# A change to a kernel

A Trainium2 kernel in raw Bass. Each change is traced through the code before it is run; then its result is given, and at the end why.

## The inputs

The reference program's inputs, by name, type and shape:

~~~text
x: float32 [4, 256, 256]
ctx_1024: float32 [4, 256, 128]
g_xattn: float32 [1]
g_ffn: float32 [1]
L0_xattn_in_proj_w: float32 [256, 128]
L0_xattn_conv_w: float32 [256, 4]
L0_xattn_conv_b: float32 [256]
L0_xattn_x_proj_w: float32 [40, 256]
L0_xattn_dt_proj_w: float32 [256, 8]
L0_xattn_dt_proj_b: float32 [256]
L0_xattn_A_log: float32 [256, 16]
L0_xattn_D: float32 [256]
L0_ffn_w_gate: float32 [1024, 256]
L0_ffn_w_up: float32 [1024, 256]
L0_ffn_w_down: float32 [256, 1024]
~~~

## The kernel

This version passes the check below. Parts that the changes do not touch are left out, as marked.

~~~python
import math
from contextlib import ExitStack
import concourse.bass as bass
from concourse import mybir
F32 = mybir.dt.float32
BF16 = mybir.dt.bfloat16
ALU = mybir.AluOpType
ACT = mybir.ActivationFunctionType
AX = mybir.AxisListType
P = 128
B, L, E = 4, 256, 256
DM, DS, DR, DC = 128, 16, 8, 4
I = 1024
HALF = E // P
LC = L // P
NI = I // P
NB = 2
STEPS = DS // NB
DVE_DRIVES = 2
AHEAD = 4
RING = 4
STATES = 3
# ... lines 23 to 29 left out
class Chain:
    def __init__(self, sem, per_batch):
        self.sem, self.per_batch = sem, per_batch
    def begin(self, eng, batch):
        self.eng, self.base, self.count = eng, batch * self.per_batch, 0
        return self
    def __call__(self, ins):
        self.count += 1
        ins.then_inc(self.sem, 1)
        self.eng.wait_ge(self.sem, self.base + self.count)
    def end(self):
        assert self.count == self.per_batch, (self.count, self.per_batch)
def gated_ssm_ffn(nc, x, ctx_1024, g_xattn, g_ffn, in_proj_w, conv_w, conv_b, x_proj_w, dt_proj_w, dt_proj_b,
                  A_log, D, w_gate, w_up, w_down, ident, hadamard, out):
    stack = ExitStack()
    with stack:
        def sb(name, shape, dt=F32):
            return stack.enter_context(nc.sbuf_tensor(name, shape, dt))
        def sem(name):
            return stack.enter_context(nc.semaphore(name))
# ... lines 50 to 52 left out
        id32 = sb("id32", [P, P])
# ... lines 54 to 60 left out
        xpwT = sb("xpwT", [P, HALF, DT0 + DR])
# ... lines 62 to 83 left out
        szT = sb("szT", [P, LC, E])
        conv = sb("conv", [P, HALF, L])
        u = sb("u", [P, 3, HALF, L])
        bc3 = sb("bc3", [3 * 2 * DS, B, L], BF16)
        high = sb("high", [2 * 2 * DS, L], BF16)
        rest = sb("rest", [2 * 2 * DS, L])
# ... lines 90 to 93 left out
        spr = sb("spr", [P, HALF, L])
        spm = spa
# ... lines 96 to 104 stand in the diff
        st2 = sb("st2", [P, LC, 6])
        mv2 = sb("mv2", [P, LC, 2])
# ... lines 107 to 112 left out
        xn = sb("xn", [P, LC, E])
# ... lines 114 to 118 left out
        q = sb("q", [P, LC, E], BF16)
        qT = sb("qT", [P, HALF, L], BF16)
        wnat = sb("wnat", [P, 3, 2 * I])
# ... lines 122 to 127 stand in the diff
        wdn = sb("wdn", [P, 1])
        inter = wnat[:, 0].rearrange("p (t n) -> p t n", t=LC)
# ... lines 130 to 138 left out
        ot = sb("ot", [P, LC, E])
        BC, GP, UP = (stack.enter_context(nc.psum_tensor(n, [P, 2 * 512], F32)) for n in ("BC", "GP", "UP"))
        PB, PC = BC[:, 0:512], BC[:, 512:1024]
        PY = stack.enter_context(nc.psum_tensor("PY", [P, 512], F32))
        yg = PY[:].rearrange("p (c e) -> p c e", c=LC)
        X = stack.enter_context(nc.psum_tensor("X", [P, 512], F32))[:]
        bank4, bank5 = GP[:, 0:512], GP[:, 512:1024]
# ... lines 146 to 150 left out
        ld_consts, ld_ctx0, ld_inw, ld_taps, ld_small, ld_ctx, ld_x, ld_had, ld_gate = (
            sem(n) for n in ("ld_consts", "ld_ctx0", "ld_inw", "ld_taps", "ld_small", "ld_ctx", "ld_x", "ld_had",
                             "ld_gate"))
        ld_conv, ld_w = sem("ld_conv"), [sem(f"ld_w{i}") for i in range(3)]
        zeroed, consts, decay_zeroed = sem("zeroed"), sem("consts"), sem("decay_zeroed")
        pe_setup, act_setup, dve_setup = sem("pe_setup"), sem("act_setup"), sem("dve_setup")
        act_gate, dve_aneg, dve_consts = sem("act_gate"), sem("dve_aneg"), sem("dve_consts")
        dve_stat1, act_r1, dve_r1 = sem("dve_stat1"), sem("act_r1"), sem("dve_r1")
        wabs_done, pe_wsum, dve_winv, pool_wt, dve_wq, pe_wT, dve_wT = (
            sem(n) for n in ("wabs_done", "pe_wsum", "dve_winv", "pool_wt", "dve_wq", "pe_wT", "dve_wT"))
        act_tap, dve_conv, dve_drive = sem("act_tap"), sem("dve_conv"), sem("dve_drive")
        had_built, dve_fold, pool_fold_last = sem("had_built"), sem("dve_fold"), sem("pool_fold_last")
        pe_B, act_B, act_decay, pool_drive, dve_scan, pe_C, dve_prod, pe_acc = (
            sem(n) for n in ("pe_B", "act_B", "act_decay", "pool_drive", "dve_scan", "pe_C", "dve_prod", "pe_acc"))
        pe_xin, dve_inwk, act_conv, act_u, pe_xdbl, dve_split, act_dtlo, pe_draw = (
            sem(n) for n in ("pe_xin", "dve_inwk", "act_conv", "act_u", "pe_xdbl", "dve_split", "act_dtlo", "pe_draw"))
        act_spread, act_sp, delta_ready, du_ready, pool_zn, act_sz, pe_szT, act_szT, pe_y, dve_x2 = (
# ... lines 168 to 173 stand in the diff
            sem(n) for n in ("dve_stat2", "act_r2", "dve_q", "pe_qT", "dve_qT", "pe_gate", "pe_up", "act_sg", "dve_mul"))
        pool_fold, pe_tp, act_tp, pe_h, dve_sc, act_tq, dve_q2, pe_q2T, dve_q2T, pe_dn, dve_out = (
            sem(n) for n in ("pool_fold", "pe_tp", "act_tp", "pe_h", "dve_sc", "act_tq", "dve_q2", "pe_q2T", "dve_q2T",
                             "pe_dn", "dve_out"))
        stored = [sem(f"stored_{t}") for t in range(LC)]
        pool_front_link = Chain(sem("pool_front_link"), 4)
        dve_front_link = Chain(sem("dve_front_link"), 3)
        dve_once = sem("dve_once")
        act_r2_link = Chain(sem("act_r2_link"), 1)
        act_sp_link = Chain(sem("act_sp_link"), 1)
        pool_stage = sem("pool_stage")
        dve_split_link = Chain(sem("dve_split_link"), 1)
        dve_gs, dve_dq = sem("dve_gs"), sem("dve_dq")
        dve_ln_link = Chain(sem("dve_ln_link"), 6)
        dve_sc_link = Chain(sem("dve_sc_link"), 2)
# ... lines 189 to 194 stand in the diff
            return BC if (f, t) in ((B - 2, 1), (B - 1, 0)) else UP
        def q2_bank(f, t):
            return (bank4 if t == 0 else X) if f < B - 2 else (X if (f, t) == (B - 1, 1) else PY[:])
        def down_bank(f, t):
            return bank5 if f < B - 2 and t == 0 else q2_bank(f, t)
        def drives_before(m):
# ... lines 201 to 207 stand in the diff
            if part == 0:
                eng.wait_ge(act_sp, n + 1)
                link(ops.tensor_scalar(spm[:], spe[:], 1.0, 1.0, ALU.mult, ALU.add))
                link(ops.tensor_scalar(spm[:], spm[:], 1.0, -1.0, ALU.mult, ALU.add))
                link(ops.tensor_tensor(spm[:], spm[:], spe[:], ALU.subtract))
            if part == 1:
                eng.wait_ge(act_decay, STEPS * (n - 1))
                link(ops.tensor_tensor(spl[:], spl[:], spm[:], ALU.subtract))
                ops.tensor_tensor(delta[:, n % 2], spl[:], spr[:], ALU.add).then_inc(delta_ready, 1)
            if part == 2:
                du_of(n, eng, ops)
                link.end()
        def fold_last(t, eng, ops, cols, done):
            eng.wait_ge(dve_mul, LC * (B - 1) + t + 1)
            for i in range(FOLDS):
# ... lines 223 to 227 left out
                if i + 1 < FOLDS:
                    eng.wait_ge(done, FOLDS * t + i + 1)
        @block.sync
        def _(sp):
# ... lines 232 to 249 left out
            for b in range(B):
                for t in range(LC):
                    sp.wait_ge(dve_out, LC * b + t + 1)
# ... lines 253 to 256 left out
        def _(pe):
# ... lines 258 to 267 left out
            def setup_weights():
# ... lines 269 to 277 left out
                for k in range(DC):
                    for h in range(HALF):
                        last = nc.tensor.transpose(UP[:, E * k + P * h:E * k + P * (h + 1)], inwk[:, k, h], id32[:])
                last.then_inc(pe_setup, 1)
            def first_in_proj():
                pe.wait_ge(dve_setup, 2)
                for h in range(HALF):
                    last = nc.tensor.matmul(bank4[:, L * h:L * (h + 1)], inw0T[:, P * h:P * (h + 1)], ctxT[:, 0, :],
                                            start=True, stop=True)
                last.then_inc(pe_xin, 1)
            def setup_late():
                pe.wait_ge(ld_ctx, 16)
                pe.wait_ge(act_setup, 1)
                for b in range(1, B):
                    for c in range(LC):
                        at = (b - 1) * L + P * c
# ... lines 294 to 310 stand in the diff
                pe.wait_ge(act_high0, b + 1)
                if m >= 1:
# ... lines 313 to 315 left out
                for n in range(NB):
                    last = nc.tensor.matmul(PC[:, L * n:L * (n + 1)], row_pick(DS + NB * j + n), bc3[:, b, :],
                                            start=True, stop=True)
                last.then_inc(pe_C, 1)
            def row_pick(r):
                return sel[:, r:r + 1].to_broadcast([3 * 2 * DS, P])
            def accumulate(g):
                b, j = divmod(g, STEPS)
# ... lines 324 to 326 left out
                for h in range(HALF):
                    for n in range(NB):
                        for c in range(LC):
                            last = nc.tensor.matmul(PY[:, E * c + P * h:E * c + P * (h + 1)],
                                                    prod[:, g % RING, h, n, P * c:P * (c + 1)], id32[:],
# ... lines 332 to 334 left out
                if j == STEPS - 1:
                    pe.wait_ge(pool_diag, 1)
                    for h in range(HALF):
                        for c in range(LC):
                            last = nc.tensor.matmul(PY[:, E * c + P * h:E * c + P * (h + 1)],
# ... lines 340 to 343 left out
            def in_proj(n, halves=range(HALF)):
                if n == 1:
                    pe.wait_ge(act_setup, 4)
                    pe.wait_ge(dve_split, n)
# ... lines 348 to 354 stand in the diff
                    for d in range(DC):
                        last = nc.tensor.matmul(front_bank(n)[:, L * h + d:L * (h + 1)],
                                                inwT[:, DC - 1 - d, P * h:P * (h + 1)], ctxT[:, n, 0:L - d],
                                                start=(d == 0), stop=(d == DC - 1))
                if h == HALF - 1:
                    last.then_inc(pe_xin, 1)
            def x_dbl(n):
                pe.wait_ge(act_u, n + 1)
                if n == 0:
# ... lines 364 to 374 stand in the diff
                if n == 0:
                    pe.wait_ge(act_setup, 2)
# ... lines 377 to 382 stand in the diff
                last.then_inc(pe_draw, 1)
            def gate_T(k):
                pe.wait_ge(act_sz, k + 1)
                if k >= 1 and k + 1 < B:
                    pe.wait_ge(act_spread, k + 2)
                if k + 1 == B:
                    pe.wait_ge(dve_out, LC * (k - 2))
                for h in range(HALF):
                    for c in range(LC):
                        last = nc.tensor.transpose((bank5 if k == 0 else X)[:, E * c + P * h:E * c + P * (h + 1)],
                                                   sz[:, h, P * c:P * (c + 1)], id32[:])
                last.then_inc(pe_szT, 1)
            def tokens_T(f):
                pe.wait_ge(dve_q, f + 1)
                if f + 1 < B:
                    pe.wait_ge(act_szT, f + 2)
                else:
                    pe.wait_ge(dve_out, LC * (f - 1))
                for c in range(LC):
                    for h in range(HALF):
                        last = nc.tensor.transpose(X.bitcast(BF16)[:, L * h + P * c:L * h + P * (c + 1)],
                                                   q[:, c, P * h:P * (h + 1)], id16[:])
                last.then_inc(pe_qT, 1)
            def gate(f, t):
                pe.wait_ge(dve_qT, f + 1)
                if f == 0 and t == 0:
                    pe.wait_ge(dve_wT, 6)
                    pe.wait_ge(act_spread, 2)
                    pe.wait_ge(act_szT, 1)
                elif t == 0 and f < B - 1:
                    pe.wait_ge(dve_out, LC * (f - 1) + 1)
# ... lines 414 to 430 left out
            def inter_T(f, t):
# ... lines 432 to 439 left out
                for a in range(NI):
                    last = nc.tensor.transpose(GP[:, P * a:P * (a + 1)], src[:, t, P * a:P * (a + 1)], id32[:])
                last.then_inc(pe_tp, 1)
            def hadamard_mm(f, t):
                pe.wait_ge(act_tp, LC * f + t + 1)
# ... lines 445 to 451 stand in the diff
                elif f == B - 1:
                    pe.wait_ge(dve_mul, LC * f + 2)
                elif t == 0:
# ... lines 455 to 458 left out
                for a in range(NI):
                    if f < B - 1:
                        last = nc.tensor.matmul(dst[:, E * (a // 2):E * (a // 2 + 1)], hT[:, t, a, :],
                                                had2[:, a % 2].rearrange("p i c -> p (i c)"),
                                                start=(a % 2 == 0), stop=(a % 2 == 1))
                    else:
                        last = nc.tensor.matmul(dst[:, P * a:P * (a + 1)], hT[:, t, a, :], had2[:, 0, 0],
                                                start=True, stop=True)
                last.then_inc(pe_h, 1)
            def q2_T(f, t):
                pe.wait_ge(dve_q2, LC * f + t + 1)
                if f < B - 2 and t == 0:
# ... lines 471 to 478 stand in the diff
                    pe.wait_ge(dve_out, LC * f + t)
                else:
                    pe.wait_ge(dve_qT, B)
# ... lines 482 to 485 left out
            def down(f, t):
                pe.wait_ge(dve_q2T, LC * f + t + 1)
                for a in range(NI):
                    last = nc.tensor.matmul(down_bank(f, t)[:, 0:E], q2T[:, t, a, :], wdT[:, a, :],
                                            start=(a == 0), stop=(a == NI - 1))
                last.then_inc(pe_dn, 1)
# ... lines 492 to 495 left out
            def weight_T(i):
                m, part = divmod(i, 2)
                pe.wait_ge(dve_wq, m + 1)
                if i == 0:
                    pe.wait_ge(dve_winv, 1)
                if i >= 2:
                    pe.wait_ge(dve_wT, i - 1)
                bk = (bank7 if i % 2 == 0 else bank6).bitcast(BF16)
                for k in range(8):
                    if m < 2:
                        blk = wq[:, m].rearrange("p (a h c) -> p h a c", a=NI, h=HALF)[:, part, k, :]
                    else:
                        a, oh = 4 * part + k // 2, k % 2
                        blk = wq[:, m].rearrange("p (o a c) -> p o a c", o=HALF, a=NI)[:, oh, a, :]
                    last = nc.tensor.transpose(bk[:, P * k:P * (k + 1)], blk, id16[:])
                last.then_inc(pe_wT, 1)
            setup()
            first_in_proj()
            setup_weights()
            pe.wait_ge(dve_consts, 1)
            x_dbl(0)
            dt_proj(0)
# ... lines 518 to 529 stand in the diff
                for s in range(STEPS):
                    g = STEPS * k + s
                    if s == 2:
                        if old:
# ... lines 534 to 555 stand in the diff
                            gate_T(0)
                        if k >= 1:
                            gate_T(k)
                    if s == 2:
                        if old:
# ... lines 561 to 605 stand in the diff
            hadamard_mm(p, 0)
            inter_T(p, 1)
            tokens_T(f)
# ... lines 609 to 614 left out
            down(p, 0)
# ... lines 616 to 619 left out
            down(p, 1)
# ... lines 621 to 623 left out
            down(f, 0)
            down(f, 1)
        @block.scalar
        def _(act):
            def setup_loads():
                act.dma_start(id32[:], ident).then_inc(ld_consts, 16)
                act.dma_start(cw[:], conv_w.rearrange("(h p) k -> p h k", p=P)).then_inc(ld_taps, 16)
                act.dma_start(gates[:, 0:1], g_xattn.partition_broadcast(P)).then_inc(ld_gate, 16)
                act.dma_start(gates[:, 1:2], g_ffn.partition_broadcast(P)).then_inc(ld_gate, 16)
# ... lines 633 to 653 stand in the diff
                for h in range(HALF):
                    last = nc.scalar.activation(conv[:, h, :], X[:, L * h:L * (h + 1)], ACT.Identity, bias=cb[:, h:h + 1])
                last.then_inc(act_conv, 1)
            def silu_u(n):
                if n == 1:
                    act.wait_ge(pe_xin, n + 1)
                    for h in range(HALF):
                        last = nc.scalar.activation(u[:, n, h], bank4[:, L * h:L * (h + 1)], ACT.Silu, bias=cb[:, h:h + 1])
                    last.then_inc(act_u, 1)
                else:
                    act.wait_ge(act_conv, n - 1)
                    if n >= 3:
                        act.wait_ge(du_ready, n - 2)
                        act.wait_ge(pe_y, n - 2)
                    nc.scalar.activation(u[:, n % 3], conv[:], ACT.Silu, bias=zero_c[:]).then_inc(act_u, 1)
# ... lines 669 to 673 left out
            def high_pieces(n):
                act.wait_ge(pe_xdbl, n + 1)
                if n >= 1:
                    act.wait_ge(dve_split, n)
                nc.scalar.copy(high[:], front_bank(n)[0:2 * 2 * DS, 0:L]).then_inc(act_high, 1)
                nc.scalar.copy(bc3[4 * DS:6 * DS, n], front_bank(n)[4 * DS:6 * DS, 0:L]).then_inc(act_high0, 1)
            def dt_rows(n):
                act.wait_ge(pe_xdbl, n + 1)
                nc.scalar.copy(dtlo[DT0:DT0 + DR, :], front_bank(n)[DT0:DT0 + DR, 0:L]).then_inc(act_dtlo, 1)
            def softplus(n):
                link = act_sp_link.begin(act, n)
                act.wait_ge(pe_draw, n + 1)
                if n >= 1:
                    act.wait_ge(delta_ready, n)
                for h in range(HALF):
                    v = dt_bank(n)[:, L * h:L * (h + 1)]
                    nc.scalar.activation(spr[:, h], v, ACT.Relu, bias=dtb[:, h:h + 1])
                    last = nc.scalar.activation(spa[:, h], v, ACT.Abs, bias=dtb[:, h:h + 1])
                last.then_inc(act_spread, 1)
                act.wait_ge(act_spread, n + 1)
                link(nc.scalar.activation(spe[:], spa[:], ACT.Exp, bias=zero_c[:], scale=-1.0))
                nc.scalar.activation(spl[:], spe[:], ACT.Ln, bias=one_c[:]).then_inc(act_sp, 1)
                link.end()
# ... lines 697 to 723 left out
            def inter_out(f, t):
                act.wait_ge(pe_tp, LC * f + t + 1)
                nc.scalar.copy(hT[:, t].rearrange("p a c -> p (a c)"), GP[:]).then_inc(act_tp, 1)
# ... lines 727 to 742 left out
            for h in range(HALF):
                last = nc.scalar.activation(conv[:, h], bank4[:, L * h:L * (h + 1)], ACT.Identity, bias=cb[:, h:h + 1],
# ... lines 745 to 748 left out
            nc.scalar.copy(xpwT[:, :, 0:DT0].rearrange("p h (i k) -> p h i k", i=3),
                           xp[:, :, DR:DR + 2 * DS].unsqueeze(2).to_broadcast([P, HALF, 3, 2 * DS]))
            nc.scalar.copy(xpwT[:, :, DT0:DT0 + DR], xp[:, :, 0:DR]).then_inc(act_setup, 1)
            act.wait_ge(pe_setup, 4)
            nc.scalar.copy(dtwT[DT0:DT0 + DR, :], PB[DT0:DT0 + DR, 0:E]).then_inc(act_setup, 1)
            act.wait_ge(ld_gate, 16 * 3)
            nc.scalar.activation(tg[:], gates[:], ACT.Tanh, bias=zero_c[:]).then_inc(act_gate, 1)
            act.wait_ge(dve_conv, 2 * (DC - 1))
            nc.scalar.activation(u[:, 0], conv[:], ACT.Silu, bias=zero_c[:]).then_inc(act_u, 1)
# ... lines 758 to 763 stand in the diff
            softplus(0)
            copy_B(0)
            act.wait_ge(pe_setup, 6)
            nc.scalar.copy(ctxT[:, 1:3], PC.rearrange("p (b l) -> p b l", b=2))
            nc.scalar.copy(ctxT[:, 3], PY[:, 0:L]).then_inc(act_setup, 1)
# ... lines 769 to 771 left out
            nc.scalar.activation(r1[:], ln1[:], ACT.Exp, bias=zero_c[:], scale=-0.5).then_inc(act_r1, 1)
# ... lines 773 to 780 stand in the diff
                old, new, front = p >= 0, f >= 0, n < B
                for s in range(STEPS):
                    g = STEPS * k + s
                    if s == 0:
                        if new:
# ... lines 786 to 791 stand in the diff
                    if s == 2:
                        if k == 0:
                            dt_rows(1)
                            gate_out(0)
                        if new:
                            scale_tokens(f)
# ... lines 798 to 808 stand in the diff
                            for_silu()
# ... lines 810 to 815 stand in the diff
                            inter_out(p, 1)
                        if k >= 1:
                            gate_out(k)
                    if s == 3:
                        if k == 0:
                            softplus(1)
# ... lines 822 to 827 stand in the diff
                            silu_gate(f, 0)
                            silu_gate(f, 1)
                        if front:
# ... lines 831 to 834 left out
                    if s == 5:
                        if front:
                            dt_rows(n)
# ... lines 838 to 845 stand in the diff
            second_norm(f)
# ... lines 847 to 856 left out
        @block.gpsimd
# ... lines 858 to 871 stand in the diff
                if n >= 1:
                    pool.wait_ge(act_sz, n)
                for h in range(HALF):
                    i = HALF * n + h
                    last = nc.gpsimd.tensor_scalar(zn[:, h], xs[:, n, h], r1[:, i:i + 1], mr1[:, i:i + 1],
                                                   ALU.mult, ALU.add)
                last.then_inc(pool_zn, 1)
            def fold_tile(f, t, stage):
# ... lines 880 to 886 left out
                nc.gpsimd.tensor_tensor(dst[:, :, 0, :], src[:, :, 0, :], src[:, :, 1, :], ALU.add)
# ... lines 888 to 893 left out
            def build_hadamard():
# ... lines 895 to 898 left out
                nc.gpsimd.tensor_scalar(v[:, 3], had[:], -1.0, 1.0, ALU.mult, ALU.mult).then_inc(had_built, 1)
# ... lines 900 to 915 left out
            for k in range(B):
                p, f, n = k - 2, k - 1, k + 2
                old, new, front = p >= 0, f >= 0, n < B
                for s in range(STEPS):
# ... lines 920 to 955 left out
                    if s == 7:
                        if new:
# ... lines 958 to 962 left out
        def _(dve):
# ... lines 964 to 968 left out
            def newton(link, r, v, tmp):
# ... lines 970 to 986 stand in the diff
                        if d == 1:
# ... lines 988 to 990 left out
                        nc.vector.scalar_tensor_tensor(out=conv[:, h, d:L], in0=bank4[:, L * h:L * (h + 1) - d],
                                                       scalar=cw[:, h, DC - 1 - d:DC - d], in1=conv[:, h, d:L],
                                                       op0=ALU.mult, op1=ALU.add).then_inc(dve_conv, 1)
            def delta_on_vector(n):
                link = dve_front_link.begin(dve, n)
                dve.wait_ge(act_sp, n + 1)
                link(nc.vector.tensor_scalar(spm[:], spe[:], 1.0, None, ALU.add))
                link(nc.vector.scalar_tensor_tensor(out=spm[:], in0=spm[:], scalar=-1.0, in1=spe[:],
                                                    op0=ALU.add, op1=ALU.subtract))
                link(nc.vector.tensor_tensor(spl[:], spl[:], spm[:], ALU.subtract))
                nc.vector.tensor_tensor(delta[:, n], spl[:], spr[:], ALU.add).then_inc(delta_ready, 1)
                du_of(n, dve, nc.vector)
                link.end()
            def first_drive(m):
                dve.wait_ge(act_B, m + 1)
                dve.wait_ge(du_ready, 1)
                for h in range(HALF):
                    last = nc.vector.tensor_tensor(drive[:, m, h], du[:, 0, h, :].unsqueeze(1).to_broadcast([P, NB, L]),
# ... lines 1009 to 1015 stand in the diff
                nc.vector.tensor_tensor(
                    prod[:, g % RING].rearrange("p h n l -> p h (n l)"),
                    state[:, g % STATES].rearrange("p h n l -> p h (n l)"),
                    PC.unsqueeze(1).to_broadcast([P, HALF, NB * L]), ALU.mult).then_inc(dve_prod, 1)
            def split(n):
                link = dve_split_link.begin(dve, n)
                k = 2 * DS
                dve.wait_ge(act_high, n + 1)
                src = front_bank(n)
                nc.vector.tensor_tensor(bc3[0:2 * k, n], src[0:2 * k, 0:L], high[:], ALU.subtract)
                link(nc.vector.tensor_tensor(rest[k:2 * k], src[k:2 * k, 0:L], high[k:2 * k], ALU.subtract))
                nc.vector.tensor_tensor(bc3[k:2 * k, n], rest[k:2 * k], bc3[k:2 * k, n], ALU.subtract
                                        ).then_inc(dve_split, 1)
                link.end()
            def residual(f):
                dve.wait_ge(pe_y, f + 1)
                dve.wait_ge(act_szT, f + 1)
                nc.vector.tensor_tensor(yg, yg, szT[:], ALU.mult).then_inc(dve_yg, 1)
                dve.wait_ge(dve_yg, f + 1)
                nc.vector.tensor_tensor(x2[:, f % 2], yg, xs[:, f], ALU.add).then_inc(dve_x2, 1)
# ... lines 1036 to 1076 left out
            def tokens_out(f):
                dve.wait_ge(pe_qT, f + 1)
                nc.vector.tensor_scalar(qT[:], X.bitcast(BF16)[:, 0:HALF * L].rearrange("p (h l) -> p h l", h=HALF),
                                        -QB, None, ALU.max).then_inc(dve_qT, 1)
            def gate_times_up(f, t):
# ... lines 1082 to 1084 left out
                nc.vector.scalar_tensor_tensor(out=inter[:, t], in0=(GP, UP)[t][:], scalar=us[:, t:t + 1], in1=sg[:, t],
                                               op0=ALU.mult, op1=ALU.mult).then_inc(dve_mul, 1)
            def absmax2(f, t):
# ... lines 1088 to 1093 left out
                nc.vector.tensor_scalar(dq2[:, t:t + 1], a, wdn[:], None, ALU.mult).then_inc(dve_dq, 1)
# ... lines 1095 to 1102 left out
            def result(f, t):
# ... lines 1104 to 1107 left out
                nc.vector.scalar_tensor_tensor(out=ot[:, t], in0=down_bank(f, t)[:, 0:E], scalar=dq2[:, t:t + 1],
                                               in1=x2[:, f % 2, t], op0=ALU.mult, op1=ALU.add).then_inc(dve_out, 1)
# ... lines 1110 to 1146 left out
            nc.vector.tensor_copy(ctxT[:, 0], bank4[:, 0:L]).then_inc(dve_setup, 1)
            dve.wait_ge(pe_setup, 2)
            nc.vector.tensor_copy(inw0T, bank5[:, 0:E]).then_inc(dve_setup, 1)
            dve.wait_ge(ld_inw, 16)
            dve.wait_ge(ld_taps, 16)
            for k in range(DC):
                for h in range(HALF):
                    last = nc.vector.tensor_scalar(inwk[:, k, h], inw[:, h], cw[:, h, k:k + 1], None, ALU.mult)
# ... lines 1155 to 1159 left out
            dve.wait_ge(act_gate, 2)
            nc.vector.tensor_scalar(aneg[:], aneg[:], -1.0, None, ALU.mult).then_inc(dve_aneg, 1)
# ... lines 1162 to 1168 stand in the diff
            nc.vector.scalar_tensor_tensor(out=mr1[:], in0=mean1, scalar=-1.0, in1=r1[:],
                                           op0=ALU.mult, op1=ALU.mult).then_inc(dve_r1, 1)
            weight_abs(1)
            for k in range(B):
                p, f, n = k - 2, k - 1, k + 2
                old, new, front = p >= 0, f >= 0, n < B
                for s in range(STEPS):
                    g = STEPS * k + s
                    if s == 1:
                        if new:
                            stats2(f, dve_ln_link.begin(dve, f))
                    if s == 3:
# ... lines 1181 to 1193 stand in the diff
                    if s == 1:
                        if new:
                            second_rstd(f, dve_ln_link)
                    if s == 2:
                        if old:
                            round_down(p, 0)
                        if new:
                            token_scale(f, dve_ln_link)
                    if s == 3:
                        if k == 0:
                            weight_means()
                        if new:
                            round_tokens(f)
                        if old:
                            q2_out(p, 0)
                            absmax2(p, 1)
                    if s == 4:
                        if old:
                            result(p, 0)
# ... lines 1213 to 1219 stand in the diff
                            gate_times_up(f, 0)
                    if s == 7:
                        if k == 0:
                            weight_out(3)
                        if old:
                            result(p, 1)
                        if new:
# ... lines 1227 to 1233 stand in the diff
                        if k == 0:
                            weight_abs(2)
                    if s == 1:
                        if old:
                            absmax2(p, 0)
                    if s == 3:
                        if new:
# ... lines 1241 to 1304 left out
~~~

## The check

Each version is built for the chip and then run in the instruction-level simulator with its race detector on. The run must end, and the outputs must be finite and agree with the reference within bounds. A version can fail by a data race, a semaphore race, a deadlock, NaN or inf, wrong values, a read of memory that it has not written, or a refusal by the build. The simulator fills memory that was never written with NaN and refuses most reads of bytes that still belong to an earlier tile. The race detector takes semaphore waits and drains, with what follows from them, as order. Queue order serves between TensorE's matmuls and transposes, except in the row-tile case below; on another engine it does not order a compute instruction's write after an earlier compute instruction's read, whatever the distance. It also counts as data races, when nothing orders them, two engines on one PSUM bank and 32-partition quadrant, reads included; two matmuls from different row tiles of one tiling mode into one bank and quadrant; and two Pool instructions in which different Q7 cores both read or both write the same 16 partitions, the cores being counted from each operand's start partition. A wait on an engine's compute instruction covers its earlier compute instructions. Most reads of SBUF or PSUM bytes last written under another tensor's name are refused, padding included.

## Change 1, to the kernel above

~~~diff
--- before.py
+++ after.py
@@ -96,9 +96,11 @@
         delta = sb("delta", [P, 2, HALF, L])
         du = sb("du", [P, 2, HALF, L])
         diag = sb("diag", [P, HALF, P])
-        Bs = sb("Bs", [P, RING, NB, L])
+        Bs = sb("Bs", [P, DVE_DRIVES, NB, L])
+        BT = sb("BT", [P, 2, LC, DS])
+        duT = sb("duT", [P, 2, LC, E])
+        driveT = sb("driveT", [P, RING, LC, NB, E])
         decay = sb("decay", [P, RING, HALF, NB, L])
-        drive = sb("drive", [P, RING, HALF, NB, L])
         state = sb("state", [P, STATES, HALF, NB, L])
         prod = sb("prod", [P, RING, HALF, NB, L])
         x2 = sb("x2", [P, 2, LC, E])
@@ -122,6 +124,7 @@
         wq = sb("wq", [P, 3, 2 * I], BF16)
         wT = sb("wT", [P, 3, 2 * I], BF16)
         hT = sb("hT", [P, LC, NI, P])
+        drive = hT.rearrange("p t a c -> p (t a c)").rearrange("p (m h n l) -> p m h n l", m=DVE_DRIVES, h=HALF, n=NB)
         wsum = sb("wsum", [P, 3])
         wmean = sb("wmean", [P, 3])
         winv = sb("winv", [P, 3])
@@ -168,6 +171,8 @@
             sem(n) for n in ("act_spread", "act_sp", "delta_ready", "du_ready", "pool_zn", "act_sz", "pe_szT", "act_szT",
                              "pe_y", "dve_x2"))
         dve_yg = sem("dve_yg")
+        pe_drive, act_BT, pe_duT, act_duT = (
+            sem(n) for n in ("pe_drive", "act_BT", "pe_duT", "act_duT"))
         act_high, act_high0, pool_diag = sem("act_high"), sem("act_high0"), sem("pool_diag")
         dve_r2, act_xn, dve_ainv, act_xr = (sem(n) for n in ("dve_r2", "act_xn", "dve_ainv", "act_xr"))
         dve_stat2, act_r2, dve_q, pe_qT, dve_qT, pe_gate, pe_up, act_sg, dve_mul = (
@@ -189,6 +194,10 @@
         block = stack.enter_context(nc.Block())
         def front_bank(n):
             return bank4 if n < 2 else X
+        def BT_part(n):
+            return front_bank(n)[:, L:L + LC * DS]
+        def duT_bank(n):
+            return bank4 if n == 1 else X
         def dt_bank(n):
             return bank5 if n == 0 else front_bank(n)
         def transform_bank(f, t):
@@ -201,7 +210,7 @@
             return m - DVE_DRIVES
         def du_of(n, eng, ops):
             if n >= 2:
-                eng.wait_ge(pool_drive, drives_before(STEPS * (n - 1)))
+                eng.wait_ge(pe_duT, n - 1)
             eng.wait_ge(delta_ready, n + 1)
             ops.tensor_tensor(du[:, n % 2], delta[:, n % 2], u[:, n % 3], ALU.mult).then_inc(du_ready, 1)
         def softplus_tail(n, eng, ops, link, part):
@@ -294,17 +303,40 @@
                         last = nc.tensor.transpose((PC if at < 512 else PY)[:, at % 512:at % 512 + P], ctxs[:, b, c], id32[:])
                 last.then_inc(pe_setup, 1)
             def B_rows(m):
-                b, j = divmod(m, STEPS)
-                pe.wait_ge(dve_split, b + 1)
-                pe.wait_ge(act_high0, b + 1)
+                pe.wait_ge(dve_split, 1)
+                pe.wait_ge(act_high0, 1)
                 if m >= 1:
                     pe.wait_ge(act_B, m)
                 else:
                     pe.wait_ge(act_setup, 2)
                 for n in range(NB):
-                    last = nc.tensor.matmul(PB[:, L * n:L * (n + 1)], row_pick(NB * j + n), bc3[:, b, :],
+                    last = nc.tensor.matmul(PB[:, L * n:L * (n + 1)], row_pick(NB * m + n), bc3[:, 0, :],
                                             start=True, stop=True)
                 last.then_inc(pe_B, 1)
+            def drive_rows(m, h):
+                pe.wait_ge(pool_drive, drives_before(m + 1))
+                if m > DVE_DRIVES or h > 0:
+                    pe.wait_ge(dve_scan, HALF * m + h)
+                else:
+                    pe.wait_ge(act_B, DVE_DRIVES)
+                for n in range(NB):
+                    for c in range(LC):
+                        last = nc.tensor.transpose(PB[:, L * n + P * c:L * n + P * (c + 1)],
+                                                   driveT[:, m % RING, c, n, P * h:P * (h + 1)], id32[:])
+                last.then_inc(pe_drive, 1)
+            def du_T(n):
+                pe.wait_ge(du_ready, n + 1)
+                if n == 1:
+                    pe.wait_ge(act_spread, 2)
+                elif n == 2:
+                    pe.wait_ge(act_conv, 2)
+                elif n == 3:
+                    pe.wait_ge(dve_qT, 2)
+                for h in range(HALF):
+                    for c in range(LC):
+                        last = nc.tensor.transpose(duT_bank(n)[:, E * c + P * h:E * c + P * (h + 1)],
+                                                   du[:, n % 2, h, P * c:P * (c + 1)], id32[:])
+                last.then_inc(pe_duT, 1)
             def C_rows(m):
                 b, j = divmod(m, STEPS)
                 pe.wait_ge(dve_split, b + 1)
@@ -348,7 +380,7 @@
                     pe.wait_ge(act_high0, n)
                     pe.wait_ge(act_dtlo, n)
                 elif n == 2:
-                    pass
+                    pe.wait_ge(act_duT, 1)
                 else:
                     pe.wait_ge(dve_qT, n - 2)
                 for h in halves:
@@ -364,11 +396,15 @@
                     pe.wait_ge(act_setup, 1)
                 if n >= 2:
                     pe.wait_ge(act_conv, n - 1)
-                if n >= 4:
-                    pe.wait_ge(dve_out, LC * (n - 3))
+                if n == 3:
+                    pe.wait_ge(act_duT, n)
                 for h in range(HALF):
                     last = nc.tensor.matmul(front_bank(n)[0:DT0 + DR, 0:L], xpwT[:, h, :], u[:, n % 3, h, :],
                                             start=(h == 0), stop=(h == HALF - 1))
+                for c in range(LC):
+                    for h in range(HALF):
+                        last = nc.tensor.matmul(BT_part(n)[:, DS * c:DS * (c + 1)], u[:, n % 3, h, P * c:P * (c + 1)],
+                                                xpwT[:, h, 0:DS], start=(h == 0), stop=(h == HALF - 1))
                 last.then_inc(pe_xdbl, 1)
             def dt_proj(n):
                 pe.wait_ge(act_dtlo, n + 1)
@@ -377,6 +413,7 @@
                 else:
                     pe.wait_ge(dve_split, n + 1)
                     pe.wait_ge(act_high0, n + 1)
+                    pe.wait_ge(act_BT, n + 1)
                 for h in range(HALF):
                     last = nc.tensor.matmul(dt_bank(n)[:, L * h:L * (h + 1)], dtwT[DT0:DT0 + DR, P * h:P * (h + 1)],
                                             dtlo[DT0:DT0 + DR, :], start=True, stop=True)
@@ -445,7 +482,7 @@
                 if f == t == 0:
                     pe.wait_ge(had_built, 1)
                 if (f, t) == (B - 2, 1):
-                    pe.wait_ge(act_B, B * STEPS)
+                    pe.wait_ge(dve_scan, HALF * B * STEPS)
                     pe.wait_ge(dve_prod, B * STEPS)
                 elif (f, t) == (B - 1, 0):
                     pe.wait_ge(act_tq, LC * f)
@@ -471,8 +508,8 @@
                     pe.wait_ge(act_tp, LC * f + 2)
                 elif f < B - 2:
                     pe.wait_ge(dve_qT, f + 2)
-                    if f + 4 < B:
-                        pe.wait_ge(act_conv, f + 3)
+                    if f == 0:
+                        pe.wait_ge(act_duT, 4)
                 elif (f, t) == (B - 2, 0):
                     pe.wait_ge(dve_x2, B)
                 elif (f, t) != (B - 1, 1):
@@ -518,12 +555,9 @@
             B_rows(0)
             setup_late()
             B_rows(1)
-            in_proj(1, [0])
-            B_rows(2)
-            in_proj(1, [1])
+            du_T(0)
             C_rows(0)
-            for m in range(3, AHEAD):
-                B_rows(m)
+            in_proj(1)
             for k in range(B):
                 p, f, n = k - 2, k - 1, k + 2
                 old, new, front = p >= 0, f >= 0, n < B
@@ -534,22 +568,14 @@
                             inter_T(p, 1)
                         if k == 0:
                             weight_sum()
-                    if s == 3:
-                        if new:
-                            tokens_T(f)
                     if s == 5:
                         if new:
                             gate(f, 1)
                     if s == 6:
-                        if k == 0:
-                            weight_T(4)
                         if old:
                             down(p, 1)
-                    if s == 7:
-                        if k == 0:
-                            weight_T(5)
-                    if g + AHEAD < B * STEPS:
-                        B_rows(g + AHEAD)
+                    if DVE_DRIVES <= g + 1 < B * STEPS:
+                        drive_rows(g + 1, 1)
                     if s == 1:
                         if k == 0:
                             x_dbl(1)
@@ -561,45 +587,56 @@
                             q2_T(p, 0)
                             hadamard_mm(p, 1)
                     if s == 4:
+                        if 1 <= k < B - 1:
+                            du_T(k + 1)
                         if new:
                             gate(f, 0)
                     if s == 5:
+                        if k == 0:
+                            du_T(1)
                         if new:
                             up(f, 0)
-                        if k == 0:
-                            weight_T(2)
                     if s == 6:
                         if new:
                             up(f, 1)
                     if g + 1 < B * STEPS:
                         C_rows(g + 1)
                     accumulate(g)
+                    if DVE_DRIVES <= g + 2 < B * STEPS:
+                        drive_rows(g + 2, 0)
                     if s == 0:
+                        if 1 <= k < B - 1:
+                            dt_proj(k + 1)
                         if old:
                             hadamard_mm(p, 0)
                     if s == 2:
-                        if old:
-                            down(p, 0)
                         if k == 0:
                             dt_proj(1)
                     if s == 3:
+                        if old:
+                            down(p, 0)
+                        if new:
+                            tokens_T(f)
                         if front:
                             in_proj(n)
+                    if s == 4:
                         if k == 0:
                             weight_T(0)
-                    if s == 4:
-                        if k == 0:
                             weight_T(1)
                         if old:
                             q2_T(p, 1)
                     if s == 5:
                         if k == 0:
+                            weight_T(2)
                             weight_T(3)
                         if front:
                             x_dbl(n)
+                    if s == 6:
+                        if k == 0:
+                            weight_T(4)
                     if s == 7:
-                        if front:
-                            dt_proj(n)
+                        if k == 0:
+                            weight_T(5)
                         if new:
                             inter_T(f, 0)
             p, f = B - 2, B - 1
@@ -633,21 +670,27 @@
                 act.dma_start(alog[:], A_log.rearrange("(h p) n -> p h n", p=P)).then_inc(ld_gate, 16)
             def copy_B(m):
                 act.wait_ge(pe_B, m + 1)
-                if RING <= m < RING + DVE_DRIVES:
-                    act.wait_ge(dve_drive, m - RING + 1)
-                elif m >= RING:
-                    act.wait_ge(pool_drive, drives_before(m - RING + 1))
-                nc.scalar.copy(Bs[:, m % RING], PB.rearrange("p (n l) -> p n l", n=NB)).then_inc(act_B, 1)
+                nc.scalar.copy(Bs[:, m], PB.rearrange("p (n l) -> p n l", n=NB)).then_inc(act_B, 1)
             def decays(m):
                 b, j = divmod(m, STEPS)
                 act.wait_ge(delta_ready, b + 1)
                 if m >= RING:
-                    act.wait_ge(dve_scan, m - RING + 1)
+                    act.wait_ge(dve_scan, HALF * (m - RING + 1))
                 for h in range(HALF):
                     for n in range(NB):
                         last = nc.scalar.activation(decay[:, m % RING, h, n, 1:L], delta[:, b % 2, h, 1:L], ACT.Exp,
                                                     bias=zero_c[:], scale=aneg[:, h, NB * j + n:NB * j + n + 1])
                 last.then_inc(act_decay, 1)
+            def copy_BT(n):
+                act.wait_ge(pe_xdbl, n + 1)
+                if n >= 2:
+                    act.wait_ge(pool_drive, drives_before(STEPS * (n - 1)))
+                nc.scalar.copy(BT[:, n % 2], BT_part(n).rearrange("p (c k) -> p c k", c=LC)).then_inc(act_BT, 1)
+            def copy_duT(n):
+                act.wait_ge(pe_duT, n + 1)
+                if n >= 2:
+                    act.wait_ge(pool_drive, drives_before(STEPS * (n - 1)))
+                nc.scalar.copy(duT[:, n % 2], duT_bank(n).rearrange("p (c e) -> p c e", c=LC)).then_inc(act_duT, 1)
             def conv_out(n):
                 act.wait_ge(pe_xin, n + 1)
                 act.wait_ge(act_u, n)
@@ -758,6 +801,7 @@
             for_exp()
             nc.scalar.activation(aneg[:], alog[:], ACT.Exp, bias=zero_c[:]).then_inc(act_gate, 1)
             dt_rows(0)
+            copy_BT(0)
             high_pieces(0)
             act.wait_ge(pe_setup, 5)
             nc.scalar.copy(inwT[:].rearrange("p k e -> p (k e)"), UP[:]).then_inc(act_setup, 1)
@@ -773,8 +817,9 @@
             act.wait_ge(dve_aneg, 1)
             act.wait_ge(decay_zeroed, 1)
             decays(0)
+            copy_B(1)
+            copy_duT(0)
             for m in range(1, AHEAD):
-                copy_B(m)
                 decays(m)
             for k in range(B):
                 p, f, n = k - 2, k - 1, k + 2
@@ -786,6 +831,7 @@
                             rstd2(f)
                     if s == 1:
                         if k == 0:
+                            copy_BT(1)
                             high_pieces(1)
                         if new:
                             second_norm(f)
@@ -798,11 +844,14 @@
                     if s == 3:
                         if old:
                             quant_down(p, 1)
+                    if s == 6:
+                        if k == 0:
+                            copy_duT(1)
                     if s == 7:
                         if front:
+                            copy_BT(n)
                             high_pieces(n)
                     if g + AHEAD < B * STEPS:
-                        copy_B(g + AHEAD)
                         decays(g + AHEAD)
                     if s == 0:
                         if k == 0:
@@ -810,6 +859,9 @@
                             silu_u(1)
                             silu_z(0)
                             for_exp()
+                    if s == 0:
+                        if 1 <= k < B - 1:
+                            softplus(k + 1)
                     if s == 1:
                         if old:
                             quant_down(p, 0)
@@ -822,6 +874,8 @@
                         if front:
                             conv_out(n)
                     if s == 4:
+                        if 1 <= k < B - 1:
+                            copy_duT(k + 1)
                         if new or k + 1 < B:
                             for_silu()
                         if new:
@@ -838,8 +892,6 @@
                     if s == 7:
                         if new:
                             inter_out(f, 0)
-                        if front:
-                            softplus(n)
             p, f = B - 2, B - 1
             rstd2(f)
             for_silu()
@@ -858,14 +910,14 @@
         def _(pool):
             def drives(m):
                 b, j = divmod(m, STEPS)
-                pool.wait_ge(act_B, m + 1)
-                pool.wait_ge(du_ready, b + 1)
-                if m >= RING:
-                    pool.wait_ge(dve_scan, m - RING + 1)
-                for h in range(HALF):
-                    last = nc.gpsimd.tensor_tensor(
-                        drive[:, m % RING, h], du[:, b % 2, h, :].unsqueeze(1).to_broadcast([P, NB, L]),
-                        Bs[:, m % RING], ALU.mult)
+                pool.wait_ge(act_BT, b + 1)
+                pool.wait_ge(act_duT, b + 1)
+                if m >= RING + DVE_DRIVES:
+                    pool.wait_ge(pe_drive, HALF * drives_before(m - RING + 1))
+                for c in range(LC):
+                    for n in range(NB):
+                        last = nc.gpsimd.tensor_scalar(driveT[:, m % RING, c, n], duT[:, b % 2, c],
+                                                       BT[:, b % 2, c, NB * j + n:NB * j + n + 1], 1.0, ALU.mult, ALU.mult)
                 last.then_inc(pool_drive, 1)
             def norm_z(n):
                 pool.wait_ge(dve_r1, 1)
@@ -970,17 +1022,19 @@
                 link(nc.vector.scalar_tensor_tensor(out=tmp, in0=r, scalar=-0.5, in1=v, op0=ALU.mult, op1=ALU.mult))
                 link(nc.vector.tensor_tensor(tmp, tmp, r, ALU.mult))
                 return nc.vector.scalar_tensor_tensor(out=r, in0=tmp, scalar=1.5, in1=r, op0=ALU.add, op1=ALU.mult)
-            def scan(g):
+            def scan(g, h):
                 dve.wait_ge(act_decay, g + 1)
                 if g < DVE_DRIVES:
                     dve.wait_ge(dve_drive, g + 1)
+                    force = drive[:, g, h].rearrange("p n l -> p (n l)")
                 else:
-                    dve.wait_ge(pool_drive, drives_before(g + 1))
+                    dve.wait_ge(pe_drive, HALF * drives_before(g) + h + 1)
+                    force = PB
                 if g >= STATES:
                     dve.wait_ge(dve_prod, g - STATES + 1)
                 nc.vector.tensor_tensor_scan(
-                    state[:, g % STATES].rearrange("p h n l -> p (h n l)"), decay[:, g % RING].rearrange("p h n l -> p (h n l)"),
-                    drive[:, g % RING].rearrange("p h n l -> p (h n l)"), 0.0, ALU.mult, ALU.add).then_inc(dve_scan, 1)
+                    state[:, g % STATES, h].rearrange("p n l -> p (n l)"), decay[:, g % RING, h].rearrange("p n l -> p (n l)"),
+                    force, 0.0, ALU.mult, ALU.add).then_inc(dve_scan, 1)
             def first_conv():
                 for d in range(1, DC):
                     for h in range(HALF):
@@ -1009,7 +1063,7 @@
                                                    Bs[:, m], ALU.mult)
                 last.then_inc(dve_drive, 1)
             def times_C(g):
-                dve.wait_ge(dve_scan, g + 1)
+                dve.wait_ge(dve_scan, HALF * (g + 1))
                 dve.wait_ge(pe_C, g + 1)
                 if g >= RING:
                     dve.wait_ge(pe_acc, g - RING + 1)
@@ -1162,7 +1216,8 @@
             first_norm()
             delta_on_vector(0)
             first_drive(0)
-            scan(0)
+            scan(0, 0)
+            scan(0, 1)
             first_drive(1)
             dve.wait_ge(act_r1, 2)
             link_once(newton(link_once, r1[:], ve1, nt1))
@@ -1181,13 +1236,18 @@
                         if k == 0:
                             split(1)
                     if s == 4:
+                        if k == 0:
+                            delta_on_vector(1)
                         if old:
                             round_down(p, 1)
                     if s == 6:
                         if old:
                             q2_out(p, 1)
                     if g + 1 < B * STEPS:
-                        scan(g + 1)
+                        scan(g + 1, 0)
+                    times_C(g)
+                    if g + 1 < B * STEPS:
+                        scan(g + 1, 1)
                     if s == 0:
                         if 1 <= k < B - 1:
                             split(k + 1)
@@ -1213,7 +1273,6 @@
                     if s == 5:
                         if k == 0:
                             weight_out(0)
-                            delta_on_vector(1)
                             weight_round(1)
                     if s == 6:
                         if new:
@@ -1227,7 +1286,6 @@
                             gate_times_up(f, 1)
                         if k == 0:
                             weight_out(5)
-                    times_C(g)
                     if s == 0:
                         if new:
                             residual(f)
~~~

### Trace

1. Hunks in order.
- Buffers: `Bs` shrinks to 2 slots; `BT`, `duT` and `driveT` are added; the old `drive` goes.
- `drive` becomes a view of `hT` with 2 slots.
- New semaphores `pe_drive, act_BT, pe_duT, act_duT`; bank helpers `BT_part` and `duT_bank`.
- `du_of` waits on `pe_duT`.
- PE: `B_rows` serves m<2 only. `drive_rows` writes PB. `du_T` writes X or bank4. The waits of `in_proj`, `x_dbl`, `dt_proj`, `hadamard_mm` and `q2_T` change. `x_dbl` gains the BT matmuls. The startup and step order move.
- ACT: `copy_BT` and `copy_duT` are added, `copy_B` is cut, and softplus for n≥2 moves to the next k.
- Pool: `drives` writes `driveT` by tensor_scalar.
- DVE: scan is split by h, `times_C` sits between the two halves, and `delta_on_vector(1)` moves to s=4 before the scan.

2. Space. Bs goes from 8192 to 4096 B. BT adds 256, duT 4096 and driveT 16384, while the old drive removes 16384. Net +256 B per partition; the total cannot be formed.
The view: hT has 2·8·128 = 2048 elements, and m·h·n·l = 2·2·2·256 = 2048. The bytes are written and read under the name hT. The first printed other writer is `inter_out(0,0)` at k=1, s=7, far behind scan(1,1).

3. Arithmetic. `BT_part` gets lhsT = u[channel, 128 positions] and rhs = `xpwT[:, h, 0:DS]`. The copy into xpwT puts the (B,C) rows first in each repeat, so columns 0:16 are B. The output is [128 positions, 16] over two K tiles. Is the x_dbl result in columns 0:256 hurt by the later `start`? The PSUM page says that start clears bits, not data, and both x_dbl matmuls are finished by then. driveT = duT·B per position; the transpose puts channel on partitions and L·n+P·c on columns, matching decay's (n l). Splitting the scan by h is sound if decay column 0 is zero; decays writes only 1:L and `decay_zeroed` guards the rest.

4. Legality. The scan's data inputs are decay in SBUF and PB in PSUM, so only one is PSUM. Pool's operands driveT, duT and BT are all SBUF, with a [P,1] fp32 scalar. PE transposes fp32 to fp32.

5. Does PB overlap? scan(g,h) brings dve_scan to 2g+h+1. `drive_rows(m,h)` waits 2m+h, the scan just before it. For (2,0) it waits act_B 2, the last copy_B. Scan(2,0) waits pe_drive 2·0+1; scan(31,1) waits 2·29+2 = 60, the last transpose. The tail `hadamard_mm(2,1)` takes BC after dve_scan 64 and dve_prod 32. Ordered.

6. driveT ring. Pool m=2..5 fill slots 2,3,0,1. At m=6, the wait is 2·drives_before(3) = 2, which is both halves of m=2. At m=31 it is 2·26 = 52, through m=27. Right.

7. BT and duT slots. copy_BT(2) and copy_duT(2) overwrite slot 0 after pool_drive 6, that is m=7. For n=3 it is 14, m=15. du: du_of(2) waits pe_duT 1. DVE's first_drive(1) also reads du slot 0; part 1 waited act_decay 8, and decays(7) waited dve_scan 8, which lies after it. Closed.

8. Main cycle, middle trip g=10. PE: drive_rows(11,1) needs scan(11,0); C_rows(11); accumulate(10) needs times_C(10); drive_rows(12,0) needs scan(11,1). DVE: scan(11,0) uses drive_rows(11,0) from g=9; times_C(10) uses C_rows(10) from g=9; scan(11,1) uses drive_rows(11,1), already queued. No cycle. At the end, the g+1 and g+2 bounds stop at 32.

9. PE waits that look ahead into DVE. down(p,0) needs q2_out(p,0) in DVE s=3 after scan(g+1,1); had it stayed at s=2 it would block drive_rows of s=3, but it is now after accumulate at s=3. gate(f,0) at s=4 needs result(p,0) behind scan(g+1,1), and `drive_rows(g + 1, 1)` is issued before it. dt_proj(1) after s=2 needs split(1), which DVE runs ahead of the s=3 scan. down(p,1) needs q2_out(p,1), ahead of the s=6 scan. weight_T(0) moved to s=4 similarly. These are consistent.

10. Batch 1 edge. dt_proj(1) leads to softplus(1) in ACT s=3, then DVE delta(1) at s=4, du_T(1) at PE s=5 and copy_duT(1) at ACT s=6; Pool drives(8) follows. PE needs drive 8 after accumulate(6). Could ACT be stuck before s=6? silu_z(1) at s=4 may need norm_z(1), whose place in the Pool loop is left out. If it followed drives(8) the chain would close; this cannot be settled from print.

11. Bank X. du_T(0) and copy_duT(0), then in_proj(2) with `act_duT, 1`. conv_out(2), x_dbl(2), copy_BT and high, split, then dt_proj(2) after `act_BT` 3. softplus(2), then gate_T(1) after act_spread 3, tokens_T(0) after act_szT 2, in_proj(3) after dve_qT 1, and conv_out(3). du_T(2) waits act_conv 2, and x_dbl(3) waits act_duT 3. In k=2, du_T(3) waits dve_qT 2 and q2_T(0,1) waits act_duT 4. gate_T(3) waits dve_out 2. All handovers are covered.

12. ACT against DVE in one bank. copy_BT reads all four quadrants of the front bank, and split reads quadrants 0 and 1. copy_BT stands before high_pieces and split waits act_high, which covers the earlier read. bank4: du_T(1) follows act_spread 2; gate(0,0) follows dve_qT 1, behind tokens_T's wait on act_szT 2, later in ACT than copy_duT(1). Bank4 at n=0: in_proj(1) waits act_high0 1, after copy_BT(0).

13. Startup. C_rows(0) now precedes in_proj(1), which carried `act_setup, 4`, while ACT copies ctxT out of PC. C_rows prints only `if m >= 1:`, then three left-out lines. Their content decides whether m=0 waits for that copy; print does not show it, and no fault is established. du_T(0) waits only du_ready 1, reachable since delta_on_vector(0) needs softplus(0), ahead of the PC copy.

14. Weight order. weight_T(2) to (5) keep their numbering and the waits dve_wT i-1. weight_T(4) after accumulate(6) also follows drive_rows(8,0), needing drive 8 from step 10. weight_out(3) at s=7 uses weight_T(3) from s=5. No printed cycle.

15. Weighing. No printed line gives a fault: counts, slots and bank handovers agree. The open places are C_rows(0) against the PC copy (a race if unguarded) and Pool's hidden order around drives(8) (a deadlock). The riskiest printed new access is PE's write of PB under the scan, closed by `pe.wait_ge(dve_scan, HALF * m + h)`. A pass is forecast, with the remaining risk in those two.

Verdict before the run: it passes the check (chance of passing: 72 in 100).

### Result

The version passed the check.

## Why change 1 passed

A near version failed with a data race:

~~~text
PsumBankConflict: PSUM bank conflict (core 0): PE WRITE(GP) and the earlier Activation READ(GP) both use PSUM bank 2, partitions 0-31, and nothing orders them: the earlier instruction is Activation instruction #15 and engine PE is only synchronized with Activation instructions through #14.
Prior Instruction I-1610 : ACT TensorCopy wait:S[pe_xdbl]>=1 out=[dt.bfloat16@high_set:[[256, 64], [1, 256]]] in=[dt.float32@GP_set:[[1024, 64], [1, 256]]]  update:S[act_high]++1
[cut]
~~~

From that version to this one (the hunks that bear on the fault; 11 others are left out):

~~~diff
--- before.py
+++ after.py
@@ -325,11 +325,4 @@
                                                    driveT[:, m % RING, c, n, P * h:P * (h + 1)], id32[:])
                 last.then_inc(pe_drive, 1)
-            def B_T(n):
-                pe.wait_ge(act_u, n + 1)
-                for c in range(LC):
-                    for h in range(HALF):
-                        last = nc.tensor.matmul(BT_part(n)[:, DS * c:DS * (c + 1)], u[:, n % 3, h, P * c:P * (c + 1)],
-                                                xpwT[:, h, 0:DS], start=(h == 0), stop=(h == HALF - 1))
-                last.then_inc(pe_BT, 1)
             def du_T(n):
                 pe.wait_ge(du_ready, n + 1)
@@ -409,4 +402,8 @@
                     last = nc.tensor.matmul(front_bank(n)[0:DT0 + DR, 0:L], xpwT[:, h, :], u[:, n % 3, h, :],
                                             start=(h == 0), stop=(h == HALF - 1))
+                for c in range(LC):
+                    for h in range(HALF):
+                        last = nc.tensor.matmul(BT_part(n)[:, DS * c:DS * (c + 1)], u[:, n % 3, h, P * c:P * (c + 1)],
+                                                xpwT[:, h, 0:DS], start=(h == 0), stop=(h == HALF - 1))
                 last.then_inc(pe_xdbl, 1)
             def dt_proj(n):
@@ -556,5 +553,4 @@
             x_dbl(0)
             dt_proj(0)
-            B_T(0)
             B_rows(0)
             setup_late()
@@ -692,5 +683,5 @@
                 last.then_inc(act_decay, 1)
             def copy_BT(n):
-                act.wait_ge(pe_BT, n + 1)
+                act.wait_ge(pe_xdbl, n + 1)
                 if n >= 2:
                     act.wait_ge(pool_drive, drives_before(STEPS * (n - 1)))
@@ -811,6 +802,6 @@
             nc.scalar.activation(aneg[:], alog[:], ACT.Exp, bias=zero_c[:]).then_inc(act_gate, 1)
             dt_rows(0)
+            copy_BT(0)
             high_pieces(0)
-            copy_BT(0)
             act.wait_ge(pe_setup, 5)
             nc.scalar.copy(inwT[:].rearrange("p k e -> p (k e)"), UP[:]).then_inc(act_setup, 1)
~~~

The tight place is bank4 during startup, which holds the `x_dbl` result and, beside it, `BT_part(0)`. In this version the BT matmuls stand inside `x_dbl`, ahead of `last.then_inc(pe_xdbl, 1)`. `dt_rows`, `copy_BT` and `high_pieces` each wait `pe_xdbl`, so no ACT read of that result can meet a BT write. The next PE write to the bank, `in_proj(1)`, waits `act_high0`, which ACT raises after `copy_BT(0)`.

The near version had a separate `B_T(0)` after `dt_proj(0)`, with only `pe.wait_ge(act_u, n + 1)`. `dt_proj(0)` had waited `act_dtlo`, hence the `dt_rows` copy, likely Activation #14. The copy into `high` (I-1610, `update:S[act_high]++1`) is #15 and needed just `pe_xdbl` at 1, which was already raised. PE's write, likely the first `B_T(0)` matmul, and that read therefore met in PSUM bank 2, partitions 0-31, unordered.

The columns differ: the read covers 0:256 and `BT_part` starts at L. The PSUM page gives the rule: guard by bank and quadrant, not by address. The message applies the same rule.

On a chip. No chip run of this version is shown, and a pass in the simulator leaves that open.

The trace in hindsight. The forecast was right. Steps 11 and 12 carry the forecast for the banks, and step 12 rightly closes `copy_BT` against `split` and `in_proj(1)`. The place that broke nearby, a BT matmul against the ACT reads of the same bank, is touched only in step 3, as a question of `start` clearing bits. That all BT writes precede `pe_xdbl` is never given as the guard.

Steps 10 and 13 rested on left-out lines. The pass settles both for the simulator: no deadlock around `drives(8)` and no reported race of `C_rows(0)` with the PC copy. The lines that guard them stay unseen. Step 8's need of `times_C(10)` by `accumulate(10)` also lies in left-out lines.

To carry over. When new matmuls write spare columns of a PSUM bank whose earlier result another engine is reading, check that they precede the increment that releases those readers, or wait for the last reader. Disjoint columns of one bank and quadrant do not separate them.
